# Timing and extent of the early reload of the attention sums from DRAM into `o_rows` on the scalar queue

A Trainium2 kernel in raw Bass, reviewed for correctness before it was run.

## The reference

~~~python
import numpy as np
import jax
import jax.numpy as jnp
def _softmax(x, axis=-1):
    return jax.nn.softmax(x, axis=axis)
def _gelu(x):
    return jax.nn.gelu(x, approximate=True)
def _silu(x):
    return jax.nn.silu(x)
def _sigmoid(x):
    return jax.nn.sigmoid(x)
def _layernorm(x, axis=-1, eps=1e-05):
    m = jnp.mean(x, axis=axis, keepdims=True)
    v = jnp.var(x, axis=axis, keepdims=True)
    return (x - m) / jnp.sqrt(v + eps)
def _scatter_add(tgt, idx, src, axis=0):
    return tgt.at[idx].add(src)
def _segment_sum(src, seg, n):
    return jax.ops.segment_sum(src, seg, n)
kernel_name = 'mk_adj_preln_d2_adj_r2_8a7747'
def setup_inputs(seed: int=0):
    np.random.seed(seed)
    _w = jnp.asarray
    def _rec_inputs():
        import jax
        import jax.numpy as jnp
        _gk = jax.random.key(seed)
        x = -5.207e-06 + 0.01001 * jax.random.normal(jax.random.fold_in(_gk, 1), (1354, 128), jnp.float32)
        _a = jax.random.bernoulli(jax.random.fold_in(_gk, 2), 0.0118168, (1354, 1354))
        _a = jnp.logical_or(_a, jnp.swapaxes(_a, -1, -2))
        _a = jnp.logical_or(_a, jnp.eye(1354, dtype=bool))
        _af = _a.astype(jnp.float32)
        _af = _af / jnp.maximum(_af.sum(-1, keepdims=True), 1.0)
        adj = _af
        return (x, adj)
    x, adj = _rec_inputs()
    def _L0_gnn_setup():
        import jax, jax.numpy as jnp
        import numpy as np
        MIN_NORM = 1e-15
        BALL_EPS = 0.004
        C_IN = 1.0
        C_OUT = 1.0
        def _norm(x):
            return jnp.clip(jnp.linalg.norm(x, axis=-1, keepdims=True), MIN_NORM, None)
        def artanh(x):
            return jnp.arctanh(jnp.clip(x, -1.0 + 1e-07, 1.0 - 1e-07))
        def proj(x, c):
            norm = _norm(x)
            maxnorm = (1.0 - BALL_EPS) / jnp.sqrt(c)
            return jnp.where(norm > maxnorm, x / norm * maxnorm, x)
        def expmap0(u, c):
            sc = jnp.sqrt(c)
            un = _norm(u)
            return jnp.tanh(sc * un) * u / (sc * un)
        def logmap0(p, c):
            sc = jnp.sqrt(c)
            pn = _norm(p)
            return artanh(sc * pn) * p / (sc * pn)
        def mobius_add(x, y, c):
            x2 = jnp.sum(x * x, -1, keepdims=True)
            y2 = jnp.sum(y * y, -1, keepdims=True)
            xy = jnp.sum(x * y, -1, keepdims=True)
            num = (1 + 2 * c * xy + c * y2) * x + (1 - c * x2) * y
            denom = 1 + 2 * c * xy + c * c * x2 * y2
            return num / jnp.clip(denom, MIN_NORM, None)
        def mobius_matvec(m, x, c):
            sc = jnp.sqrt(c)
            xn = _norm(x)
            mx = x @ m.T
            mxn = _norm(mx)
            res = jnp.tanh(mxn / xn * artanh(sc * xn)) * mx / (mxn * sc)
            zero_rows = jnp.all(mx == 0, axis=-1, keepdims=True)
            return jnp.where(zero_rows, jnp.zeros_like(res), res)
        key = jax.random.key(seed)
        k1, k2, k3, k4 = jax.random.split(key, 4)
        N, din, dout = (8192, 128, 128)
        x = jax.random.normal(k1, (N, din), dtype=jnp.float32) * 0.01
        adj = jax.random.uniform(k2, (N, N), dtype=jnp.float32)
        adj = adj / jnp.sum(adj, axis=-1, keepdims=True)
        bound = math_bound = float(np.sqrt(2.0) * np.sqrt(6.0 / (din + dout)))
        weight = jax.random.uniform(k3, (dout, din), dtype=jnp.float32, minval=-bound, maxval=bound)
        bias = jax.random.normal(k4, (dout,), dtype=jnp.float32) * 0.01
        return {'x': x, 'adj': adj, 'weight': weight, 'bias': bias}
    _L0_gnn_all = _L0_gnn_setup()
    _L0_gnn_in = {k: v for k, v in _L0_gnn_all.items() if k in ('weight', 'bias')}
    del _L0_gnn_all
    def _L1_gnn_setup():
        import jax, jax.numpy as jnp
        import numpy as np
        N = 512
        D = 128
        H = 8
        key = jax.random.key(seed)
        ks = jax.random.split(key, 7)
        s = (D * H) ** (-0.5)
        return {'x': jax.random.normal(ks[0], (N, D), dtype=jnp.float32), 'spatial_encoding': jax.random.normal(ks[1], (N, N), dtype=jnp.float32), 'edge_encoding': jax.random.normal(ks[2], (N, N), dtype=jnp.float32), 'Wq': jax.random.normal(ks[3], (D * H, D), dtype=jnp.float32) * s, 'Wk': jax.random.normal(ks[4], (D * H, D), dtype=jnp.float32) * s, 'Wv': jax.random.normal(ks[5], (D * H, D), dtype=jnp.float32) * s, 'Wo': jax.random.normal(ks[6], (D, D * H), dtype=jnp.float32) * s}
    _L1_gnn_all = _L1_gnn_setup()
    _L1_gnn_in = {k: v for k, v in _L1_gnn_all.items() if k in ('Wq', 'Wk', 'Wv', 'Wo')}
    del _L1_gnn_all
    return {'x': x, 'adj': adj, 'L0_gnn_weight': _L0_gnn_in['weight'], 'L0_gnn_bias': _L0_gnn_in['bias'], 'L1_gnn_Wq': _L1_gnn_in['Wq'], 'L1_gnn_Wk': _L1_gnn_in['Wk'], 'L1_gnn_Wv': _L1_gnn_in['Wv'], 'L1_gnn_Wo': _L1_gnn_in['Wo']}
def reference(x, adj, L0_gnn_weight, L0_gnn_bias, L1_gnn_Wq, L1_gnn_Wk, L1_gnn_Wv, L1_gnn_Wo):
    import jax
    import jax.numpy as jnp
    def _L0_gnn_ref(x, adj, weight, bias):
        import jax, jax.numpy as jnp
        import numpy as np
        MIN_NORM = 1e-15
        BALL_EPS = 0.004
        C_IN = 1.0
        C_OUT = 1.0
        def _norm(x):
            return jnp.clip(jnp.linalg.norm(x, axis=-1, keepdims=True), MIN_NORM, None)
        def artanh(x):
            return jnp.arctanh(jnp.clip(x, -1.0 + 1e-07, 1.0 - 1e-07))
        def proj(x, c):
            norm = _norm(x)
            maxnorm = (1.0 - BALL_EPS) / jnp.sqrt(c)
            return jnp.where(norm > maxnorm, x / norm * maxnorm, x)
        def expmap0(u, c):
            sc = jnp.sqrt(c)
            un = _norm(u)
            return jnp.tanh(sc * un) * u / (sc * un)
        def logmap0(p, c):
            sc = jnp.sqrt(c)
            pn = _norm(p)
            return artanh(sc * pn) * p / (sc * pn)
        def mobius_add(x, y, c):
            x2 = jnp.sum(x * x, -1, keepdims=True)
            y2 = jnp.sum(y * y, -1, keepdims=True)
            xy = jnp.sum(x * y, -1, keepdims=True)
            num = (1 + 2 * c * xy + c * y2) * x + (1 - c * x2) * y
            denom = 1 + 2 * c * xy + c * c * x2 * y2
            return num / jnp.clip(denom, MIN_NORM, None)
        def mobius_matvec(m, x, c):
            sc = jnp.sqrt(c)
            xn = _norm(x)
            mx = x @ m.T
            mxn = _norm(mx)
            res = jnp.tanh(mxn / xn * artanh(sc * xn)) * mx / (mxn * sc)
            zero_rows = jnp.all(mx == 0, axis=-1, keepdims=True)
            return jnp.where(zero_rows, jnp.zeros_like(res), res)
        mv = mobius_matvec(weight, x, C_IN)
        res = proj(mv, C_IN)
        hyp_bias = proj(expmap0(bias[None, :], C_IN), C_IN)
        h = proj(mobius_add(res, hyp_bias, C_IN), C_IN)
        xt = logmap0(h, C_IN)
        support_t = adj @ xt
        h = proj(expmap0(support_t, C_IN), C_IN)
        xt = jax.nn.relu(logmap0(h, C_IN))
        h = proj(expmap0(xt, C_OUT), C_OUT)
        return h
    def _L1_gnn_ref(x, spatial_encoding, edge_encoding, Wq, Wk, Wv, Wo):
        import jax, jax.numpy as jnp
        import numpy as np
        N = 512
        D = 128
        H = 8
        n, d = x.shape
        h = Wq.shape[0] // d
        scale = d ** (-0.5)
        q = (x @ Wq.T).reshape(d, n, h)
        k = (x @ Wk.T).reshape(d, n, h)
        v = (x @ Wv.T).reshape(d, n, h)
        a = jnp.einsum('dnh,dmh->dnm', q, k) * scale
        a = a + spatial_encoding + edge_encoding
        a = jax.nn.softmax(a, axis=2)
        out = jnp.einsum('dnm,dmh->dnh', a, v)
        out = out.reshape(n, h * d)
        return out @ Wo.T
    h = jnp.maximum(_layernorm(x, axis=-1), 0.0)
    x = x + _L0_gnn_ref(h, adj, L0_gnn_weight, L0_gnn_bias)
    h = jnp.maximum(_layernorm(x, axis=-1), 0.0)
    x = x + _L1_gnn_ref(h, adj, adj, L1_gnn_Wq, L1_gnn_Wk, L1_gnn_Wv, L1_gnn_Wo)
    return x
_drawn_inputs = setup_inputs
def setup_inputs(seed=0):
    import zlib
    import numpy as np
    out = dict(_drawn_inputs(seed))
    spreads = {}
    factors = {'L0_gnn_bias': 8.0, 'L1_gnn_Wq': 8.0, 'L1_gnn_Wk': 8.0}
    for name, (base, spread) in spreads.items():
        noise = np.random.default_rng([zlib.crc32(name.encode()), seed]).standard_normal(out[name].shape)
        drawn = base * np.exp(spread * noise) if base else spread * noise
        out[name] = jnp.asarray(drawn.astype(out[name].dtype))
    for name, factor in factors.items():
        out[name] = (out[name] * factor).astype(out[name].dtype)
    return out
~~~

## The kernel before

This version passed the check below.

Parts that the change does not touch are left out, as marked.

~~~python
import concourse.bass as bass
from concourse import mybir
from contextlib import ExitStack
F32 = mybir.dt.float32
F16 = mybir.dt.float16
ALU = mybir.AluOpType
ACT = mybir.ActivationFunctionType
AX_X = mybir.AxisListType.X
N, D, H = 1354, 128, 8
P = 128
C = D * H
HEADS = D
FLAT = N * D
TILES = -(-N // P)
FULL = N // TILES
ROWS = FULL + 1
LASTROW = FULL * TILES
PADN = TILES * P
ADJW = TILES * ROWS
LN_EPS = 1e-5
MIN_NORM = 1e-15
MAX_NORM = 1.0 - 0.004
ARTANH_CLIP = 1.0 - 2.0 ** -23
ARTANH_MAX_NORM = 3.1063029
SCALE = float(D) ** -0.5
HALF = N // 2
BANK = 512
PEW = 160
POOLW = 860
EDGES = (0, 512, PEW + POOLW, N)
EXP_COLS = [(a, b - a) for a, b in zip(EDGES, EDGES[1:])]
SUMW = 339
SUM_COLS = [(c * SUMW, min(SUMW, N - c * SUMW)) for c in range(4)]
VROW = H + 1
LEAD = 3
LAG = 4
BLOCKS = [(r, min(P, N - r)) for r in range(0, N, P)]
STAGES = 5
V_STAGES = 3
FIRST_MAX = 3
EARLY = (HEADS - 4) * N // PADN
STAGED_FROM = (TILES * N - 3 * 2 * C) // N
QUARTER = BANK // D
def build_block(nc, x, adj_t, w0_t, bias, wqk, wv, wo, out):
    ctx = ExitStack()
    with ctx:
        def sb(name, shape, dt=F32):
            return ctx.enter_context(nc.sbuf_tensor(name, shape, dt))
        def ps(name, shape):
            return ctx.enter_context(nc.psum_tensor(name, shape, F32))
        def sem(name):
            return ctx.enter_context(nc.semaphore(name))
        q_split = nc.dram_tensor("q_split", (2 * H, FLAT), F16, kind="Internal").ap()
        k_split = nc.dram_tensor("k_split", (2 * H, FLAT), F16, kind="Internal").ap()
        v_rows = nc.dram_tensor("v_rows", (FLAT, VROW), F32, kind="Internal").ap()
        o_cols = nc.dram_tensor("o_cols", (VROW, FLAT), F32, kind="Internal").ap()
        adj_max_row = nc.dram_tensor("adj_max_row", (1, N), F32, kind="Internal").ap()
        adj_sb = sb("adj_sb", [P, TILES * ADJW])
        adj = adj_sb[:].rearrange("p (t n) -> p t n", t=TILES)
        ring = sb("ring", [P, TILES * N])
        probs = [ring[:, t * N:(t + 1) * N] for t in range(TILES)]
        rows_x = sb("rows_x", [P, TILES * D])
        shared = sb("shared", [P, VROW * PADN])
        wqk_sb, wv_sb = shared[:, 0:2 * C], shared[:, 2 * C:3 * C]
        row_t = shared[:, 3 * C:3 * C + ADJW]
        v_stage = shared[:, 4448:4448 + V_STAGES * D * VROW].rearrange("p (b c) -> p b c", b=V_STAGES)
        o_rows = shared[:].rearrange("p (h c) -> p h c", h=VROW)
        x_rows = rows_x[:].rearrange("p (t d) -> p t d", t=TILES)
        rows_t = row_t.rearrange("p (t r) -> p t r", t=TILES)
        rows_in_order = row_t.rearrange("p (r t) -> p t r", t=TILES)
        work = [ring[:, i * 1536:(i + 1) * 1536].rearrange("p (t d) -> p t d", d=D) for i in range(3)]
        adj_max_b = ring[:, 4608:4608 + N]
        adj_tile_max = ring[:, 6144:6144 + ADJW]
        w0_sb = ring[:, 7552:7552 + D]
        adj_part = ring[:, 7680:7680 + PEW]
        stage_words = 2 * C
        stage_at = [shared[:, VROW * PADN - stage_words:VROW * PADN],
                    *[ring[:, TILES * N - b * stage_words:TILES * N - (b - 1) * stage_words] for b in (1, 2, 3)],
                    shared[:, VROW * PADN - 2 * stage_words:VROW * PADN - stage_words]]
        stage = [s.bitcast(F16).rearrange("p (w r c) -> p w r c", w=2, r=2 * H) for s in stage_at]
        stat = sb("stat", [P, 13, TILES + 1])
        adj_parts = [adj[:, t, 0:PEW].bitcast(F16).rearrange("p (a n) -> p a n", a=2) for t in range(TILES)]
        ident_h = sb("ident_h", [P, P], F16)
        adj_row_max = sb("adj_row_max", [P, TILES])
        wo_sb = sb("wo_sb", [P, H * D])
        ident = sb("ident", [P, P])
        q_max = [sb(f"q_max{b}", [P, PADN], F16) for b in range(2)]
        k_max = [sb(f"k_max{b}", [P, PADN], F16) for b in range(2)]
        q_exp = [sb(f"q_exp{b}", [P, PADN], F16) for b in range(2)]
        k_exp = [sb(f"k_exp{b}", [P, PADN], F16) for b in range(2)]
        v_sb = [sb(f"v_sb{b}", [P, TILES * VROW]) for b in range(2)]
        half_max = [sb(f"half_max{b}", [P, TILES, 2]) for b in range(2)]
        neg_max = [sb(f"neg_max{b}", [P, TILES], F16) for b in range(2)]
        o_sb = [sb(f"o_sb{b}", [P, SUMW]) for b in range(2)]
        o_t = [ring[:, b * 1024:(b + 1) * 1024].rearrange("p (h r) -> p h r", h=H) for b in range(2)]
        recip_sum = ring[:, 2048:2048 + PADN]
        y_rows = ring[:, 4096:4096 + PADN].rearrange("p (t d) -> p t d", t=TILES)
        s_ps = ps("s_ps", [P, 4, BANK])
        t_ps = ps("t_ps", [P, 3, BANK])
        o_ps = ps("o_ps", [P, BANK])
        s_slot = [s_ps[:, 2 * b:2 * b + 2, :].rearrange("p b c -> p (b c)") for b in range(2)]
        proj_bank = [t_ps[:, b, :] for b in range(3)] + [o_ps[:]]
        x_loaded, w0_loaded, w_loaded, adj_loaded = sem("x_loaded"), sem("w0_loaded"), sem("w_loaded"), sem("adj_loaded")
        ident_set, pads_zeroed, pads_set = sem("ident_set"), sem("pads_zeroed"), sem("pads_set")
        dve_step, pool_step = sem("dve_step"), sem("pool_step")
        stat_ready, stat_done = sem("stat_ready"), sem("stat_done")
        rows_ready, rows_turned, rows_t_ready = sem("rows_ready"), sem("rows_turned"), sem("rows_t_ready")
        mx_ready, xt_ready, support_ready = sem("mx_ready"), sem("xt_ready"), sem("support_ready")
        tile_max_ready, tile_max_turned, row_max_ready = sem("tile_max_ready"), sem("tile_max_turned"), sem("row_max_ready")
        row_max_stored, row_max_loaded = sem("row_max_stored"), sem("row_max_loaded")
        adj_shifted, e_ready = sem("adj_shifted"), sem("e_ready")
        proj_done, high_done, low_done = sem("proj_done"), sem("high_done"), sem("low_done")
        qk_stored = [sem(f"qk_stored{b}") for b in range(STAGES)]
        v_stored = [sem(f"v_stored{b}") for b in range(V_STAGES)]
        max_ops_loaded = [sem(f"max_ops_loaded{b}") for b in range(2)]
        exp_ops_loaded = [sem(f"exp_ops_loaded{b}") for b in range(2)]
        v_loaded = [sem(f"v_loaded{b}") for b in range(2)]
        neg_max_placed = [sem(f"neg_max_placed{b}") for b in range(2)]
        scores_ready, scores_maxed = sem("scores_ready"), sem("scores_maxed")
        neg_max_ready = sem("neg_max_ready")
        shifted_ready, exp_done = sem("shifted_ready"), sem("exp_done")
        vec_probs, pool_probs = sem("vec_probs"), sem("pool_probs")
        tile_summed, sums_copied = sem("tile_summed"), sem("sums_copied")
        sums_stored = [sem(f"sums_stored{b}") for b in range(2)]
        o_early, o_loaded, recip_ready, normed_v, normed_p = sem("o_early"), sem("o_loaded"), sem("recip_ready"), sem("normed_v"), sem("normed_p")
        o_turned, o_t_low, o_t_high, y_ready, y_added, out_stored = sem("o_turned"), sem("o_t_low"), sem("o_t_high"), sem("y_ready"), sem("y_added"), sem("out_stored")
        block = ctx.enter_context(nc.Block())
        def head_loop(eng, steps, before_last_pair=None):
            for off in range(2):
                steps(0, off)
            with eng.Fori(1, HEADS // 2 - 1) as it:
                for off in range(2):
                    steps(it, off)
            if before_last_pair:
                before_last_pair()
            for off in range(2):
                steps(HEADS // 2 - 1, off)
        def exists(it, off):
            return not isinstance(it, int) or 0 <= 2 * it + off < HEADS
        def head(it, off):
            return it * 2 + off
        def turn(it, off):
            return it + off // 2
        def flat_tiles(arr):
            return arr[:, 0:LASTROW * D].rearrange("r (p c) -> p r c", c=TILES * D)
        def first_maxima(block_number):
            u = 2 * (block_number - FIRST_MAX)
            return [v for v in (u, u + 1) if 0 <= v < TILES + LEAD]
        @block.sync
        def _(sp):
            sp.dma_start(x_rows[0:FULL, :, :], x[0:LASTROW, :].rearrange("(p t) d -> p t d", t=TILES)).then_inc(x_loaded, 16)
            sp.dma_start(x_rows[FULL:ROWS, :, :],
                         x[LASTROW:N, :].unsqueeze(1).to_broadcast([1, TILES, D])).then_inc(x_loaded, 16)
            sp.dma_start(w0_sb, w0_t).then_inc(w0_loaded, 16)
            sp.dma_start(work[0][0:ROWS, TILES, :], bias.to_broadcast([ROWS, D])).then_inc(w0_loaded, 16)
            for t0, t1 in ((0, 4), (4, 8), (8, TILES)):
                sp.dma_start(adj[0:FULL, t0:t1, 0:N],
                             adj_t[0:LASTROW, :].rearrange("(p t) n -> p t n", t=TILES)[:, t0:t1, :]).then_inc(adj_loaded, 16)
            sp.dma_start(adj[FULL:ROWS, :, 0:N],
                         adj_t[LASTROW:N, :].unsqueeze(1).to_broadcast([1, TILES, N])).then_inc(adj_loaded, 16)
            sp.dma_start(wqk_sb, wqk).then_inc(w_loaded, 16)
            sp.dma_start(wv_sb, wv).then_inc(w_loaded, 16)
            sp.dma_start(wo_sb[:], wo).then_inc(w_loaded, 16)
            sp.wait_ge(row_max_ready, 1)
            sp.dma_start(adj_max_row[0, 0:LASTROW].rearrange("(p t) -> p t", t=TILES), adj_row_max[0:FULL, :]).then_inc(row_max_stored, 16)
            sp.dma_start(adj_max_row[0:1, LASTROW:N], adj_row_max[FULL:ROWS, 0:1]).then_inc(row_max_stored, 16)
            sp.wait_ge(row_max_stored, 32)
            sp.dma_start(adj_max_b[0:ROWS, :], adj_max_row.to_broadcast([ROWS, N])).then_inc(row_max_loaded, 16)
            def load_operands(q_dst, k_dst, it, off, signal):
                cols = bass.ds(head(it, off) * N, N)
                for i in range(2):
                    sp.dma_start(q_dst[2 * H * i:2 * H * (i + 1), 0:N], q_split[:, cols]).then_inc(signal, 16)
                    for j in range(2):
                        r = 2 * H * i + H * j
                        sp.dma_start(k_dst[r:r + H, 0:N], k_split[H * i:H * (i + 1), cols]).then_inc(signal, 16)
            def load_v(it, off):
                b, first = off % 2, head(it, off) * N
                src = v_rows[bass.ds(first, LASTROW), :].rearrange("(p t) c -> p (t c)", t=TILES)
                sp.dma_start(v_sb[b][0:FULL, :], src).then_inc(v_loaded[b], 16)
                sp.dma_start(v_sb[b][FULL:ROWS, 0:VROW], v_rows[bass.ds(first + LASTROW, 1), :]).then_inc(v_loaded[b], 16)
            def place_neg_max(b):
                sp.dma_start(q_exp[b][4 * H:4 * H + 1, 0:LASTROW], neg_max[b][0:FULL, :]).then_inc(neg_max_placed[b], 16)
                sp.dma_start(q_exp[b][4 * H:4 * H + 1, LASTROW:N], neg_max[b][FULL:ROWS, 0:1]).then_inc(neg_max_placed[b], 16)
            def store_sums(it, off):
                b = off % 2
                for c, (c0, w) in enumerate(SUM_COLS):
                    sp.dma_start(o_cols[:, bass.ds(head(it, off) * N + c0, w)],
                                 o_sb[b][32 * c:32 * c + VROW, 0:w]).then_inc(sums_stored[b], 16)
            v_by_row = v_rows.rearrange("(r j) c -> r (j c)", j=D)
            for k, (r0, n) in enumerate(BLOCKS):
                sp.wait_ge(low_done, 4 * (k + 1))
                for w, arr in enumerate((q_split, k_split)):
                    sp.dma_start(arr[:, r0 * D:(r0 + n) * D].rearrange("r (p j) -> p r j", j=D),
                                 stage[k % STAGES][0:n, w, :, :]).then_inc(qk_stored[k % STAGES], 16)
                sp.wait_ge(high_done, 6 * (k + 1))
                sp.dma_start(v_by_row[r0:r0 + n, :], v_stage[0:n, k % V_STAGES, :]).then_inc(v_stored[k % V_STAGES], 16)
                if k == FIRST_MAX + 5:
                    sp.wait_ge(neg_max_ready, 1)
                    place_neg_max(0)
                if k == 1:
                    sp.wait_ge(qk_stored[0], 32)
                    sp.wait_ge(v_stored[0], 16)
                    sp.wait_ge(pads_set, 1)
                    for off in range(2):
                        load_operands(q_max[off], k_max[off], 0, off, max_ops_loaded[off])
                    load_operands(q_exp[0], k_exp[0], 0, 0, exp_ops_loaded[0])
                    load_v(0, 0)
            for b in range(STAGES):
                sp.wait_ge(qk_stored[b], 32 * len(BLOCKS[b::STAGES]))
            for b in range(V_STAGES):
                sp.wait_ge(v_stored[b], 16 * len(BLOCKS[b::V_STAGES]))
            def head_steps(it, off):
                b = off % 2
                if exists(it, off + 2):
                    sp.wait_ge(scores_ready, head(it, off) * (2 * TILES) + 2 * TILES)
                    load_operands(q_max[b], k_max[b], it, off + 2, max_ops_loaded[b])
                if exists(it, off + 1):
                    if exists(it, off - 1):
                        sp.wait_ge(shifted_ready, head(it, off) * (3 * TILES))
                    load_operands(q_exp[1 - b], k_exp[1 - b], it, off + 1, exp_ops_loaded[1 - b])
                    if exists(it, off - 1):
                        sp.wait_ge(tile_summed, head(it, off) * TILES)
                    load_v(it, off + 1)
                if exists(it, off - 1):
                    sp.wait_ge(sums_copied, head(it, off))
                    store_sums(it, off - 1)
                if exists(it, off + 1):
                    sp.wait_ge(neg_max_ready, head(it, off) + 2)
                    place_neg_max(1 - b)
            head_loop(sp, head_steps)
            sp.wait_ge(sums_copied, HEADS)
            store_sums(HEADS // 2 - 1, 1)
            for b in range(2):
                sp.wait_ge(sums_stored[b], 64 * (HEADS // 2))
            sp.dma_start(o_rows[EARLY:FULL, :, :], flat_tiles(o_cols)[EARLY:FULL, :, :]).then_inc(o_loaded, 16)
            last = o_cols[:, LASTROW * D:FLAT].unsqueeze(0).unsqueeze(2).to_broadcast([1, VROW, TILES, D])
            sp.dma_start(o_rows[FULL:ROWS, :, :].rearrange("p h (t c) -> p h t c", t=TILES), last).then_inc(o_loaded, 16)
# ... lines 238 to 246 left out
        def _(pool):
# ... lines 248 to 268 left out
            A = slice(0, ROWS)
            pool.wait_ge(pads_set, 1)
            pool.wait_ge(row_max_loaded, 16)
            pool.wait_ge(support_ready, 1)
            for t in range(TILES):
                high, low = adj_parts[t][A, 0, :], adj_parts[t][A, 1, :]
                link(tt(adj_part[A, :], adj[A, t, 0:PEW], adj_max_b[A, 0:PEW], ALU.subtract))
                link(nc.gpsimd.tensor_scalar(adj_part[A, :], adj_part[A, :], 2.0 / SCALE, None, ALU.mult))
                link(nc.gpsimd.tensor_copy(high, adj_part[A, :]))
                link(tt(low, adj_part[A, :], high, ALU.subtract))
                tt(adj[A, t, PEW:N], adj[A, t, PEW:N], adj_max_b[A, PEW:N], ALU.subtract).then_inc(adj_shifted, 1)
            pool.wait_ge(e_ready, TILES)
            def head_steps(it, off):
                for t in range(TILES):
                    pool.wait_ge(exp_done, head(it, off) * (3 * TILES) + 3 * t + 2)
                    cols = slice(PEW, PEW + POOLW)
                    nc.gpsimd.tensor_tensor(probs[t][0:ROWS, cols], probs[t][0:ROWS, cols], adj[0:ROWS, t, cols],
                                            ALU.mult).then_inc(pool_probs, 1)
            head_loop(pool, head_steps)
            for t in range(TILES):
                pool.wait_ge(recip_ready, t + 1)
                part = o_rows[A, H // 2:H, t * D:(t + 1) * D]
                tt(part, part, recip_sum[A, t * D:(t + 1) * D].unsqueeze(1).to_broadcast([ROWS, H // 2, D]),
                   ALU.mult).then_inc(normed_p, 1)
        @block.scalar
        def _(act):
            def row_stat(n, dst, src, func, **more):
                act.wait_ge(stat_ready, n)
                nc.scalar.activation(dst, src, func, **more).then_inc(stat_done, 1)
            A = slice(0, ROWS)
            row_stat(1, stat[A, 2, 0:TILES], stat[A, 1, 0:TILES], ACT.Sqrt)
            row_stat(2, stat[A, 1, 0:TILES], stat[A, 0, 0:TILES], ACT.Sqrt)
            row_stat(3, stat[A, 3, :], stat[A, 2, :], ACT.Sqrt)
            row_stat(4, stat[A, 8, 0:TILES], stat[A, 7, 0:TILES], ACT.Ln)
            row_stat(5, stat[A, 9, :], stat[A, 8, :], ACT.Tanh)
            row_stat(6, stat[A, 1, 0:TILES], stat[A, 0, 0:TILES], ACT.Sqrt)
            row_stat(7, stat[A, 8, 0:TILES], stat[A, 7, 0:TILES], ACT.Ln)
            row_stat(8, stat[A, 1, 0:TILES], stat[A, 0, 0:TILES], ACT.Sqrt)
            row_stat(9, stat[A, 1, 0:TILES], stat[A, 0, 0:TILES], ACT.Sqrt)
            row_stat(10, stat[A, 3, 0:TILES], stat[A, 2, 0:TILES], ACT.Tanh)
            row_stat(11, stat[A, 2, 0:TILES], stat[A, 1, 0:TILES], ACT.Sqrt)
            act.wait_ge(ident_set, 5)
            c_all = 0
            for k, (r0, n) in enumerate(BLOCKS):
                if k >= STAGES:
                    act.wait_ge(qk_stored[k % STAGES], 32 * (k // STAGES))
                if k >= V_STAGES:
                    act.wait_ge(v_stored[k % V_STAGES], 16 * (k // V_STAGES))
                for c in range(6):
                    act.wait_ge(proj_done, c_all + 1)
                    src = proj_bank[c_all % 4][0:n, :]
                    if c < 4:
                        dst = stage[k % STAGES][0:n, c // 2, 4 * (c % 2):4 * (c % 2) + 4, :]
                        src = src.rearrange("p (h j) -> p h j", j=D)
                    else:
                        dst = v_stage[0:n, k % V_STAGES, (c - 4) * 64 * VROW:(c - 3) * 64 * VROW].rearrange("p (j k) -> p j k", k=VROW)[:, :, 0:H]
                        src = src.rearrange("p (j k) -> p j k", k=H)
                    nc.scalar.activation(dst, src, ACT.Copy).then_inc(high_done, 1)
                    c_all += 1
                act.wait_ge(adj_shifted, k + 1)
                nc.scalar.activation(adj[A, k, PEW:N], adj[A, k, PEW:N], ACT.Exp, scale=2.0).then_inc(e_ready, 1)
            def head_steps(it, off):
                b = off % 2
                for i in range(TILES):
                    if isinstance(it, int) and it == off == 0 and i == STAGED_FROM:
                        for b in range(STAGES):
                            act.wait_ge(qk_stored[b], 32 * len(BLOCKS[b::STAGES]))
                    if exists(it, off - 1):
                        act.wait_ge(tile_summed, head(it, off) * TILES + (i + 1 - TILES))
                    for c, (c0, w) in enumerate(EXP_COLS):
                        act.wait_ge(shifted_ready, head(it, off) * (3 * TILES) + 3 * i + c + 1)
                        dst = t_ps[A, c, 0:w] if c == 2 else probs[i][A, c0:c0 + w]
                        nc.scalar.activation(dst, t_ps[A, c, 0:w], ACT.Exp, scale=SCALE).then_inc(exp_done, 1)
                        if i == LAG and c == 0 and exists(it, off - 1):
                            copy_sums(it, off - 1)
            def copy_sums(it, off):
                b = off % 2
                act.wait_ge(tile_summed, head(it, off) * TILES + TILES)
                if exists(it, off - 2):
                    act.wait_ge(sums_stored[b], turn(it, off) * 64)
                nc.scalar.activation(o_sb[b][:], o_ps[:, 0:SUMW], ACT.Copy).then_inc(sums_copied, 1)
            def before_last_pair():
                act.wait_ge(sums_stored[0], 64 * (HEADS // 2 - 2))
                act.wait_ge(sums_stored[1], 64 * (HEADS // 2 - 2))
                for h in range(VROW):
                    act.dma_start(o_rows[0:EARLY, h, :], flat_tiles(o_cols)[0:EARLY, h, :]).then_inc(o_early, 16)
            head_loop(act, head_steps, before_last_pair)
            copy_sums(HEADS // 2 - 1, 1)
            for t in range(TILES):
                act.wait_ge(o_turned, t + 1)
                if t >= 2:
                    act.wait_ge(y_ready, t - 1)
                nc.scalar.activation(o_t[t % 2][:, 0:4, 0:ROWS], s_ps[:, 2 * (t % 2), :].rearrange("p (h r) -> p h r", r=D)[:, :, 0:ROWS],
                                     ACT.Copy).then_inc(o_t_low, 1)
        @block.vector
        def _(dve):
            steps = [0]
            asked = [0]
            def link(ins):
                steps[0] += 1
                ins.then_inc(dve_step, 1)
                dve.wait_ge(dve_step, steps[0])
            def ask(ins):
                asked[0] += 1
                ins.then_inc(stat_ready, 1)
                dve.wait_ge(stat_done, asked[0])
            A = slice(0, ROWS)
            tt, ts, stt = nc.vector.tensor_tensor, nc.vector.tensor_scalar, nc.vector.scalar_tensor_tensor
            def st(i, n=TILES):
                return stat[A, i, 0:n]
            def wide(i, n=TILES):
                return st(i, n).unsqueeze(2).to_broadcast([ROWS, n, D])
            def layernorm_relu(src, dst, centred, square):
                link(nc.vector.reduce_sum(st(0), src, AX_X))
                link(ts(st(0), st(0), -1.0 / D, None, ALU.mult))
                link(tt(centred, src, wide(0), ALU.add))
                link(tt(square, centred, centred, ALU.mult))
                link(nc.vector.reduce_sum(st(1), square, AX_X))
                ask(ts(st(1), st(1), 1.0 / D, LN_EPS, ALU.mult, ALU.add))
                link(nc.vector.reciprocal(st(2), st(2)))
                return stt(out=dst, in0=centred, scalar=0.0, in1=wide(2), op0=ALU.max, op1=ALU.mult)
            def artanh(dst, z):
                link(ts(st(4), st(z), 1.0, None, ALU.add))
                link(ts(st(5), st(z), -1.0, 1.0, ALU.mult, ALU.add))
                link(nc.vector.reciprocal(st(6), st(5)))
                ask(tt(st(7), st(4), st(6), ALU.mult))
                link(tt(st(4), st(z), st(z), ALU.mult))
                link(ts(st(5), st(4), 1.0 / 7, 1.0 / 5, ALU.mult, ALU.add))
                link(tt(st(5), st(5), st(4), ALU.mult))
                link(ts(st(5), st(5), 1.0 / 3, None, ALU.add))
                link(tt(st(5), st(5), st(4), ALU.mult))
                link(ts(st(5), st(5), 1.0, None, ALU.add))
                link(tt(st(5), st(5), st(z), ALU.mult))
                link(ts(st(8), st(8), 0.5, None, ALU.mult))
                link(ts(st(6), st(z), 0.1, None, ALU.is_lt))
                link(tt(st(5), st(5), st(8), ALU.subtract))
                link(tt(st(5), st(5), st(6), ALU.mult))
                link(tt(st(dst), st(8), st(5), ALU.add))
            dve.wait_ge(x_loaded, 32)
            h0 = work[1][A, 0:TILES, :]
            sq = work[2][A, 0:TILES, :]
            layernorm_relu(x_rows[A], h0, h0, sq).then_inc(rows_ready, 1)
            dve.wait_ge(rows_ready, 1)
            link(tt(sq, h0, h0, ALU.mult))
            ask(nc.vector.reduce_sum(st(0), sq, AX_X))
            link(ts(st(10), st(1), MIN_NORM, None, ALU.max))
            dve.wait_ge(rows_turned, 1)
            for b in range(3):
                k = min(QUARTER, TILES - QUARTER * b)
                ins = nc.vector.tensor_copy(rows_t[:, QUARTER * b:QUARTER * b + k, :],
                                            s_ps[:, b, 0:k * D].rearrange("p (t r) -> p t r", r=D)[:, :, 0:ROWS])
            ins.then_inc(rows_t_ready, 1)
            dve.wait_ge(w0_loaded, 32)
            dve.wait_ge(mx_ready, 1)
            for b in range(3):
                k = min(QUARTER, TILES - QUARTER * b)
                link(nc.vector.tensor_copy(work[0][A, QUARTER * b:QUARTER * b + k, :],
                                           t_ps[A, b, 0:k * D].rearrange("p (t d) -> p t d", d=D)))
            ALLR = TILES + 1
            mx = work[0][A, 0:ALLR, :]
            sqa = work[2][A, 0:ALLR, :]
            link(tt(sqa, mx, mx, ALU.mult))
            ask(nc.vector.reduce_sum(st(2, ALLR), sqa, AX_X))
            link(ts(st(3, ALLR), st(3, ALLR), MIN_NORM, None, ALU.max))
            link(ts(st(11), st(10), ARTANH_CLIP, None, ALU.min))
            artanh(12, 11)
            link(nc.vector.reciprocal(st(4), st(10)))
            link(tt(st(4), st(4), st(3), ALU.mult))
            link(tt(st(8), st(4), st(12), ALU.mult))
            ask(nc.vector.tensor_copy(stat[A, 8, TILES:ALLR], stat[A, 3, TILES:ALLR]))
            link(ts(st(9, ALLR), st(9, ALLR), MAX_NORM, None, ALU.min))
            link(nc.vector.reciprocal(st(4, ALLR), st(3, ALLR)))
            link(tt(st(4, ALLR), st(4, ALLR), st(9, ALLR), ALU.mult))
# ... lines 442 to 448 left out
            link(ts(st(6), st(6), 2.0, 1.0, ALU.mult, ALU.add))
            link(ts(st(7), st(6), y2, None, ALU.add))
            link(ts(st(8), st(5), y2, None, ALU.mult))
            link(tt(st(8), st(8), st(6), ALU.add))
            link(ts(st(8), st(8), MIN_NORM, None, ALU.max))
            link(nc.vector.reciprocal(st(8), st(8)))
            link(ts(st(9), st(5), -1.0, 1.0, ALU.mult, ALU.add))
# ... lines 456 to 461 left out
            ask(nc.vector.reduce_sum(st(0), sq, AX_X))
            link(ts(st(10), st(1), MIN_NORM, None, ALU.max))
            link(ts(st(11), st(10), MAX_NORM, None, ALU.min))
            artanh(12, 11)
            link(nc.vector.reciprocal(st(4), st(10)))
# ... lines 467 to 488 left out
            ask(nc.vector.reduce_sum(st(0), sq, AX_X))
            link(ts(st(1), st(1), MIN_NORM, None, ALU.max))
            link(nc.vector.reciprocal(st(2), st(1)))
            link(ts(st(1), st(1), ARTANH_MAX_NORM, None, ALU.min))
            link(tt(st(1), st(1), st(2), ALU.mult))
            link(stt(out=sup, in0=sup, scalar=0.0, in1=wide(1), op0=ALU.max, op1=ALU.mult))
            link(tt(sq, sup, sup, ALU.mult))
            ask(nc.vector.reduce_sum(st(0), sq, AX_X))
            ask(ts(st(2), st(1), MIN_NORM, None, ALU.max))
            link(ts(st(3), st(3), MAX_NORM, None, ALU.min))
            link(nc.vector.reciprocal(st(2), st(2)))
            link(tt(st(2), st(2), st(3), ALU.mult))
# ... lines 501 to 513 left out
            def join_halves(it, off):
                b = off % 2
                dve.wait_ge(scores_maxed, head(it, off) * (2 * TILES) + 2 * TILES)
                if exists(it, off - 2):
                    dve.wait_ge(neg_max_placed[b], turn(it, off) * 32)
                nc.vector.tensor_reduce(neg_max[b][:], half_max[b][:], AX_X, ALU.max, negate=True).then_inc(neg_max_ready, 1)
            def product(it, off, t):
                if exists(it, off - 1):
                    dve.wait_ge(tile_summed, head(it, off) * TILES + (t + 1 - TILES))
                dve.wait_ge(exp_done, head(it, off) * (3 * TILES) + 3 * (t + 1))
# ... lines 524 to 526 left out
            for k, (r0, n) in enumerate(BLOCKS):
# ... lines 528 to 535 left out
                def maximum(i, half):
                    if i < len(tiles):
                        if tiles[i] == 0 and half == 0:
                            dve.wait_ge(pads_set, 1)
                        max_half(0, tiles[i] // TILES, tiles[i] % TILES, half)
                        if tiles[i] % TILES == TILES - 1 and half == 1:
                            join_halves(0, 0)
                low(0)
# ... lines 544 to 550 left out
            dve.wait_ge(e_ready, TILES)
            def head_steps(it, off):
                for i in range(TILES):
                    ahead, s = off + 1 + (i + LEAD) // TILES, (i + LEAD) % TILES
                    for half in range(2):
                        if exists(it, ahead):
                            max_half(it, ahead, s, half)
                    product(it, off, i)
                    if s == TILES - 1 and exists(it, ahead):
                        join_halves(it, ahead)
            head_loop(dve, head_steps)
            dve.wait_ge(o_early, 16 * VROW)
            dve.wait_ge(o_loaded, 32)
# ... lines 564 to 584 left out
        def _(pe):
# ... lines 586 to 618 left out
            def score_half(it, off, s, half, static_first):
                b = off % 2
                if s == 0 and half == 0:
                    pe.wait_ge(max_ops_loaded[b], turn(it, off) * 96 + 96)
                if not static_first:
                    pe.wait_ge(scores_maxed, head(it, off) * (2 * TILES) + 2 * s + half - 1)
                q = q_max[b][:, s::TILES]
# ... lines 626 to 628 left out
            def shifted_third(it, off, t, c):
                b = off % 2
                if t == 0 and c == 0:
                    pe.wait_ge(exp_ops_loaded[b], turn(it, off) * 96 + 96)
                    pe.wait_ge(neg_max_placed[b], turn(it, off) * 32 + 32)
                if t > 0 or exists(it, off - 1):
                    if c == 2:
                        pe.wait_ge(vec_probs, head(it, off) * TILES + t)
                    else:
                        pe.wait_ge(exp_done, head(it, off) * (3 * TILES) + 3 * t + c - 2)
                c0, w = EXP_COLS[c]
                ins = mm(t_ps[:, c, 0:w], k_exp[b][:, t::TILES], q_exp[b][:, c0:c0 + w], start=True, stop=c > 0 or not PEW)
                if c == 0 and PEW:
                    mm(t_ps[:, 0, 0:PEW], ident_h[0:ROWS, :], adj_parts[t][0:ROWS, 0, :], start=False, stop=False)
                    ins = mm(t_ps[:, 0, 0:PEW], ident_h[0:ROWS, :], adj_parts[t][0:ROWS, 1, :], start=False, stop=True)
                ins.then_inc(shifted_ready, 1)
            def weighted_sum(it, off, t):
                b = off % 2
                if t == 0:
                    pe.wait_ge(v_loaded[b], turn(it, off) * 32 + 32)
                    if exists(it, off - 1):
                        pe.wait_ge(sums_copied, head(it, off))
                pe.wait_ge(vec_probs, head(it, off) * TILES + t + 1)
# ... lines 652 to 683 left out
            pe.wait_ge(adj_shifted, TILES)
            def head_steps(it, off):
                for i in range(TILES):
                    ahead, s = off + 1 + (i + LEAD) // TILES, (i + LEAD) % TILES
                    if exists(it, ahead):
                        score_half(it, ahead, s, 0, False)
                    shifted_third(it, off, i, 0)
                    shifted_third(it, off, i, 1)
                    if exists(it, ahead):
                        score_half(it, ahead, s, 1, False)
                    shifted_third(it, off, i, 2)
                    back = off if i >= LAG else off - 1
                    if exists(it, back):
                        weighted_sum(it, back, (i - LAG) % TILES)
            head_loop(pe, head_steps)
            for t in range(TILES - LAG, TILES):
                weighted_sum(HEADS // 2 - 1, 1, t)
            for t in range(TILES + 1):
                if t < TILES:
# ... lines 703 to 720 left out
def kernel(x, adj, L0_gnn_weight, L0_gnn_bias, L1_gnn_Wq, L1_gnn_Wk, L1_gnn_Wv, L1_gnn_Wo):
# ... lines 722 to 737 left out
    args = [nc.dram_tensor(n, a.shape, F32, kind="ExternalInput").ap() for n, a in arrays.items()]
    out = nc.dram_tensor("out", (N, D), F32, kind="ExternalOutput").ap()
# ... lines 740 to 743 left out
~~~

## The change

Most of the per-head sums written to `o_cols` are read back into `o_rows` while the head loop still runs, so that little is left to load after it. The change moves this read-back from just before the last pair of heads to the second tile of the last head. By then the sums of 126 heads are stored instead of 124, so `EARLY` grows and the final load on the sync queue shrinks. The hook in `head_loop` is dropped, and `head_steps` of the scalar engine calls `bring_back_sums` itself.

~~~diff
--- before.py
+++ after.py
@@ -37,9 +37,9 @@
 BLOCKS = [(r, min(P, N - r)) for r in range(0, N, P)]
 STAGES = 5
 V_STAGES = 3
 FIRST_MAX = 3
-EARLY = (HEADS - 4) * N // PADN
+EARLY = (HEADS - 2) * N // PADN
 STAGED_FROM = (TILES * N - 3 * 2 * C) // N
 QUARTER = BANK // D
 def build_block(nc, x, adj_t, w0_t, bias, wqk, wv, wo, out):
     ctx = ExitStack()
@@ -124,16 +124,14 @@
         sums_stored = [sem(f"sums_stored{b}") for b in range(2)]
         o_early, o_loaded, recip_ready, normed_v, normed_p = sem("o_early"), sem("o_loaded"), sem("recip_ready"), sem("normed_v"), sem("normed_p")
         o_turned, o_t_low, o_t_high, y_ready, y_added, out_stored = sem("o_turned"), sem("o_t_low"), sem("o_t_high"), sem("y_ready"), sem("y_added"), sem("out_stored")
         block = ctx.enter_context(nc.Block())
-        def head_loop(eng, steps, before_last_pair=None):
+        def head_loop(eng, steps):
             for off in range(2):
                 steps(0, off)
             with eng.Fori(1, HEADS // 2 - 1) as it:
                 for off in range(2):
                     steps(it, off)
-            if before_last_pair:
-                before_last_pair()
             for off in range(2):
                 steps(HEADS // 2 - 1, off)
         def exists(it, off):
             return not isinstance(it, int) or 0 <= 2 * it + off < HEADS
@@ -340,20 +338,22 @@
                         dst = t_ps[A, c, 0:w] if c == 2 else probs[i][A, c0:c0 + w]
                         nc.scalar.activation(dst, t_ps[A, c, 0:w], ACT.Exp, scale=SCALE).then_inc(exp_done, 1)
                         if i == LAG and c == 0 and exists(it, off - 1):
                             copy_sums(it, off - 1)
+                    if not exists(it, off + 1) and i == 1:
+                        bring_back_sums()
             def copy_sums(it, off):
                 b = off % 2
                 act.wait_ge(tile_summed, head(it, off) * TILES + TILES)
                 if exists(it, off - 2):
                     act.wait_ge(sums_stored[b], turn(it, off) * 64)
                 nc.scalar.activation(o_sb[b][:], o_ps[:, 0:SUMW], ACT.Copy).then_inc(sums_copied, 1)
-            def before_last_pair():
-                act.wait_ge(sums_stored[0], 64 * (HEADS // 2 - 2))
-                act.wait_ge(sums_stored[1], 64 * (HEADS // 2 - 2))
+            def bring_back_sums():
+                for b in range(2):
+                    act.wait_ge(sums_stored[b], 64 * (HEADS // 2 - 1))
                 for h in range(VROW):
                     act.dma_start(o_rows[0:EARLY, h, :], flat_tiles(o_cols)[0:EARLY, h, :]).then_inc(o_early, 16)
-            head_loop(act, head_steps, before_last_pair)
+            head_loop(act, head_steps)
             copy_sums(HEADS // 2 - 1, 1)
             for t in range(TILES):
                 act.wait_ge(o_turned, t + 1)
                 if t >= 2:
~~~

## The check

The check is the build for the chip, then a run in the instruction-level simulator with its race detector on. The run must end, and the outputs must be finite and agree with the reference within bounds. The ways it can end:

A. it passes
B. a data race: two accesses to the same memory (SBUF, PSUM or DRAM) that nothing orders, a PSUM bank conflict among them
C. a semaphore race: a wait that different increments can meet, or an increment or clear that is not ordered with a wait and can change what the wait sees
D. deadlock or hang: instructions wait on each other for ever, whether the build finds the cycle, the simulator stops, or the run times out
E. NaN or inf turns up in an output or on the way
F. wrong values: finite, but they differ from the reference by more than the check allows
G. a read of memory that was never written or still holds another tile's data, or an access out of bounds
H. the build refuses the kernel: no space, an operand or instruction that the hardware rules do not allow, or a check of the builder such as low-precision accumulation
I. the chip stops the program with an error

## The review, before the run

**Extent of the early read.** `TILES` is 11, `FULL` 123, `ROWS` 124 and `PADN` 1408. The new `EARLY` is 126·1354 // 1408 = 170604 // 1408 = 121. Rows 0 to 120 of `flat_tiles(o_cols)` cover flat columns 0 to 170367. Heads 0 to 125 fill columns 0 to 170603, so every column read belongs to a finished head. Head 126 starts at 170604, which leaves 236 columns of margin. Each read takes one `h` row, so the concurrent stores of heads 126 and 127 touch other addresses in all nine rows.

**When the call fires.** The guard is `if not exists(it, off + 1) and i == 1`. Inside `Fori`, `it` is not an int, so `exists` is true and nothing is emitted. At `it=63, off=0`, head 127 exists. Only `it=63, off=1` gives 128, which does not exist. The call is therefore emitted once. It issues nine DMAs and gives `o_early` 144, matching `dve.wait_ge(o_early, 16 * VROW)`.

**Wait values.** `store_sums` issues four DMAs, so one head adds 64. The wait is 64·63 on each parity. Heads 0, 2, …, 124 are 63 stores, and heads 1, 3, …, 125 are 63 stores.

Later stores cannot fill the count. The store of head 126 needs `sums_copied` at 127, which ACT raises at head 127, `i == LAG` (4), after the call at `i == 1`. Two stores of one parity are never in flight together, because `copy_sums` waits `turn(it, off) * 64` before overwriting `o_sb[b]`. Each wait can be met only by the full set of stores it names.

**Deadlock.** ACT at head 127, tile 1 needs the store of head 125. SP issues that store in its step for head 126:
- It first waits for `shifted_ready` at 126·33 and `tile_summed` at 126·11. The last work that either counts is head 125's.
- It then waits for `sums_copied` at 126, which ACT raised at head 126, tile 4.
- The store precedes `place_neg_max(1)` in SP order. PE needs that placement before head 127's first scores, so the store is already issued when ACT reaches the wait.

Only DMA latency remains, and there is no cycle.

**Removed waits.** The old hook waited for 64·62 on both parities before head 126. Nothing else relied on it. `copy_sums` for head 125 has `turn(63, -1)` = 62 and waits 62·64 itself. Head 126 waits 63·64, as does head 127.

**Destination `o_rows`.** It aliases `shared`, which held the weights, `row_t`, `v_stage` and two `stage` buffers. SP waits for all `qk_stored` and `v_stored` before its head loop. ACT inherits that order through `sums_stored`, and the projection reads precede the stores. The DMA now comes later than before, so this order is no weaker. `probs` lives in `ring`, and `v_sb` and `o_sb` have tensors of their own.

**Split of rows.** ACT writes partitions 0 to 120, SP writes 121 and 122 through `o_rows[EARLY:FULL, :, :]`, and partition 123 comes from `last`. The pieces are disjoint and complete. SP's final load follows the 64·64 wait on both parities. DVE still waits for both `o_early` and `o_loaded`.

**Shapes and build.** Both sides of each early DMA are [121, 1408] with matching dtypes, and descriptor counts are small. `bring_back_sums` is bound before `head_loop(act, head_steps)` runs. Every visible caller of `head_loop` passes two arguments.

**Numerics and PSUM.** No arithmetic, bank or PE wait changes. ACT pauses between tiles, and its consumers wait on `exp_done`.

**Least trust.** The pairing of `EARLY` with the 64·63 waits deserves it. One head too few would read unwritten or racing columns of `o_cols`. The numbers close it with 236 columns to spare.

Chances: A 94, B 2, C 1, D 1, E 0.3, F 0.5, G 0.6, H 0.5, I 0.1.

Forecast: A

## The result

The version passed the check.

## Which parts matter

Each of these was run through the same check:

- the change without its part at lines 41 to 41 (from `EARLY = (HEADS - 4) * N // PADN`) of the kernel before: passed the check
- the change without its part at lines 128 to 128 (from `def head_loop(eng, steps, before_last_pair=None):`) of the kernel before: passed the check

## Why

The change rests on three things agreeing: how far the early read reaches, what ACT waits for, and where in ACT's order the call stands.

**Reach against wait.** `EARLY` is now 126·1354 // 1408 = 121, so `flat_tiles(o_cols)[0:EARLY, h, :]` reads flat columns 0 to 170367. Heads 0 to 125 fill columns 0 to 170603, and head 126 starts at 170604. That leaves 236 columns to spare. The wait `act.wait_ge(sums_stored[b], 64 * (HEADS // 2 - 1))` asks for 63 stores of each parity, which are heads 0, 2, …, 124 and 1, 3, …, 125. `store_sums` issues four DMAs of 16, so 64 per head is right.

Two slips here would break it, neither of them run. With 127 in place of 126, `EARLY` would be 122 and the read would reach column 171775, inside head 126, whose store that wait does not cover. Keeping the old 64·62 waits with the new `EARLY` would leave the columns of head 125 unordered against their stores.

**The count is exact.** When ACT reaches the call, no store beyond the 63rd of a parity can have been issued. SP stores head 126 only after `sp.wait_ge(sums_copied, head(it, off))` with 127. ACT raises that value at `i == LAG` of head 127, later in its own stream than `i == 1`. The count of 64·63 can therefore be made up only of the named stores, all landed.

**No cycle.** ACT copies the sums of head 125 at tile 4 of head 126. SP then stores them, and ACT waits for that store at tile 1 of head 127. The copy stands before the wait in ACT's code.

A place before that copy would have reversed this. With the new count at the old hook, or at tile 1 of head 126, ACT would wait on `sums_stored[1]` first. Its own `copy_sums` for head 125, at tile 4 of head 126, would stand later in the same stream. SP could not store without that copy, and the kernel would hang. This was not run.

**Emitted once.** `not exists(it, off + 1)` is false inside `Fori`, where `it` is not an int. Outside the loop it is true only at `it = 63, off = 1`. Nine DMAs give `o_early` 144, which `dve.wait_ge(o_early, 16 * VROW)` expects.

**Both loads use one boundary.** SP's last load takes `o_rows[EARLY:FULL, :, :]`, so a change of `EARLY` below `FULL` moves both pieces together and every row stays covered. The run that kept `(HEADS - 4)` confirms this. There `EARLY` is 119, the early read ends at column 167551, the 63-store waits are stricter than needed, and SP takes rows 119 to 122. It passed.

**The removed hook.** Nothing else leaned on its waits, because `copy_sums` guards `o_sb` itself with `turn(it, off) * 64`. The run that kept the old signature of `head_loop` passed too. The default of `None` means callers with two arguments see no difference.

**What the evidence does not settle.** Neither part left out is needed for correctness. No run moved the call, changed the 64·63 waits, or restored the hook's body. That the place of the call and the 64·63 waits keep the kernel safe is read from the code. Whether the change saves time is not shown.

## On a chip

The pass says nothing about speed on a chip, and no timing is shown. That a full semaphore count means the data has landed rests on the Trainium skill's page "DMA: Bandwidth & Descriptors". By that page's rule for splitting a transfer, 121 rows would use 11 engines where 119 would use 7, if the row dimension is the one it looks at; this was not run.

## The review in hindsight

The review forecast a pass and was right. The deciding step was setting the read's last column, 170367, against the start of head 126 at 170604, and then counting the stores behind 64·63 on each parity. It also showed that a store of head 126 could not feed the count, because ACT raises `sums_copied` to 127 only after the call. It closed the deadlock question by following ACT's copy of head 125 to SP's store.

One phrase is loose: "PE needs that placement before head 127's first scores". The wait on `neg_max_placed` stands in `shifted_third`, not in `score_half`, and the first scores of head 127 are computed at tiles 8 to 10 of head 125, because `LEAD` is 3. The conclusion survives, since ACT's exponentials of head 127 wait on `shifted_ready`, which `shifted_third` raises.

The review could have added that the new count at the hook's old place would hang. That shows why the call had to move along with the number.

## What to carry to other kernels

When a read-back of partial results is moved or enlarged, compute its last address and compare it with the end of the last producer whose store is awaited. Then find where the waiting engine itself contributes to that store, and check that its contribution stands before the wait in its own code. When the size of the early part changes, check too that the final load starts at the same constant, as it did in the run with the old `EARLY`.
